# A change to a kernel

A Trainium2 kernel in raw Bass. Each change is traced through the code before it is run; then its result is given, and at the end why.

## The inputs

From the reference program:

~~~python
kernel_name = 'mk_vit_tower_cls_d2_tok_img768_r4_f3ec01'
~~~

The reference program's inputs, by name, type and shape:

~~~text
x: float32 [16, 3, 96, 96]
cls_tok: float32 [1, 1, 192]
L0_tok_W_proj: float32 [192, 768]
L0_tok_b_proj: float32 [192]
L0_attn_w_qkv: float32 [576, 192]
L0_attn_b_qkv: float32 [576]
L0_attn_w_proj: float32 [192, 192]
L0_attn_b_proj: float32 [192]
L0_ffn_gate_w: float32 [192, 4]
L0_ffn_gate_b: float32 [4]
L0_ffn_gate_center: float32 [4]
L0_ffn_w1: float32 [4, 192, 768]
L0_ffn_b1: float32 [4, 768]
L0_ffn_w2: float32 [4, 768, 192]
L0_ffn_b2: float32 [4, 192]
L1_attn_w_qkv: float32 [192, 576]
L1_attn_w_proj: float32 [192, 192]
L1_attn_b_proj: float32 [192]
L1_ffn_scale: float32 [192]
L1_ffn_gate_w: float32 [16, 192]
L1_ffn_gate_b: float32 [16]
L1_ffn_w1: float32 [16, 192, 384]
L1_ffn_b1: float32 [16, 384]
L1_ffn_w2: float32 [16, 192, 192]
L1_ffn_b2: float32 [16, 192]
~~~

## The kernel

This version passes the check below. Parts that the changes do not touch are left out, as marked.

~~~python
from contextlib import ExitStack
import concourse.bass as bass
from concourse import mybir
F32 = mybir.dt.float32
F32R = mybir.dt.float32r
ALU = mybir.AluOpType
ACT = mybir.ActivationFunctionType
AX_X = mybir.AxisListType.X
P = 128
IMAGES = 16
PATCH = 16
SIDE = 6
CHANNELS = 3
EMBED = 192
REST = EMBED - P
SEQ = SIDE * SIDE + 1
TOKENS = IMAGES * SEQ
HALF = TOKENS // 2
HALF_IMAGES = IMAGES // 2
TILES = (TOKENS + P - 1) // P
LAST = TOKENS - (TILES - 1) * P
PATCH_CHUNKS = CHANNELS * PATCH * PATCH // P
HEADS = 12
HEAD = EMBED // HEADS
HEADS_A = P // HEAD
HEADS_B = HEADS - HEADS_A
TRIO = 3
TRIOS = HEADS // TRIO
VCOLS = TRIO * HEAD + TRIO
STACK = TRIO * SEQ
# ... lines 31 to 37 left out
UNITS = 3
# ... lines 39 to 44 left out
GROUPS = [[0, 1, 2], [3, 4, 5], [6, 7], [8, 9, 10], [11, 12, 13], [14, 15]]
EARLY = dict(ident=P, cos=HALF, sin=HALF, head=HEADS_A, trio=TRIO * HEAD, bqk=6, bv=2, bproj=EMBED)
# ... lines 47 to 51 left out
    at, out = 0, {}
# ... lines 53 to 56 left out
EARLY_AT, EARLY_N = places(EARLY)
# ... lines 58 to 66 left out
FFN0_N = 2 * HIDDEN0 + CHUNKS0 * EMBED
# ... lines 68 to 70 left out
def vit_tower(nc, x, w_embed, start, early, late, mult, att0, att1, ffn0, ffn1, v_dram, out):
    ctx = ExitStack()
    with ctx:
# ... lines 74 to 82 left out
        def keep(name, shape, dtype=F32):
# ... lines 84 to 89 left out
        def placed(at, *tensors):
            out_ = []
            for name, shape, dtype in tensors:
                t, at = here(name, shape, dtype, at)
                out_.append(t)
            return out_
# ... lines 96 to 99 left out
        x_hi = keep("x_hi", [P, TOKENS], F32R)
        x_lo = keep("x_lo", [P, TOKENS], F32R)
        x_rest = keep("x_rest", [P, TOKENS], F32R)
        ce = keep("ce", [P, EARLY_N])
# ... lines 104 to 116 left out
        one = keep("one", [P, 1])
# ... lines 118 to 131 left out
        r_split = region(2 * 2 * FFN0_N * 4)
        r_att_w = region(2 * ATT0_N * 4)
        r_att_raw = region(ATT0_N * 4)
# ... lines 135 to 137 left out
        vb = keep("vb", [STACK, IMAGES, TRIOS, VCOLS])
# ... lines 139 to 148 left out
        (a0,) = placed(r_att_w, ("a0", [P, 2, ATT0_N], F32R))
        (a1,) = placed(r_att_w, ("a1", [P, 2, ATT1_N], F32R))
        (f0_raw,) = placed(r_raw, ("f0_raw", [P, 2, FFN0_N], F32))
        (f1_raw,) = placed(r_raw, ("f1_raw", [P, 2, FFN1_N], F32))
        (f0,) = placed(r_split, ("f0", [P, 2, 2, FFN0_N], F32R))
        (f1,) = placed(r_split, ("f1", [P, 2, 2, FFN1_N], F32R))
        up1, down1 = f1[:, :, :, 0:UP1_N], f1[:, :, :, UP1_N:]
        turn1, turn2 = placed(r_work, ("turn1", [P, TOKENS], F32), ("turn2", [P, TOKENS], F32))
        o_sb, k_a, k_b, kb_a, kb_b, probs, probs_t, o_div, o_max = placed(
            r_work, ("o_sb", [SEQ, IMAGES, EMBED], F32), ("k_a", [P, TOKENS], F32), ("k_b", [REST, TOKENS], F32),
            ("kb_a", [P, IMAGES, HEADS_A, SEQ], F32), ("kb_b", [REST, IMAGES, HEADS_B, SEQ], F32),
# ... lines 160 to 166 stand in the diff
            r_work, ("glu", [P, 2, TOKENS], F32), ("act1", [P, 2, TOKENS], F32),
            ("lin", [P, 2, TOKENS], F32), ("prod", [P, TOKENS], F32), ("hid1", [P, 2, TOKENS], F32),
            ("hid1_hi", [P, 2 * UNITS, TOKENS], F32R), ("hid1_lo", [P, 2 * UNITS, TOKENS], F32R))
        (gate_bc,) = placed(r_att_w, ("gate_bc", [P, 4, TOKENS], F32))
        assert peak[0] <= nc.sbuf_usable_end, peak[0] - nc.sbuf_usable_end
        ps = ctx.enter_context(nc.psum_tensor("ps", [P, 8, 512], F32))
        def cut(tensor, at, name):
            return tensor[:, at[name][0]:at[name][1]]
        ident = cut(ce, EARLY_AT, "ident")
        def rows_of(t):
            return P if t < TILES - 1 else LAST
        def halves(ap):
            return ap.rearrange("p (a c) -> p a c", a=2)
        def token_out(t):
            return ps[0:rows_of(t), t // 2, (t % 2) * EMBED:(t % 2 + 1) * EMBED]
        last_out = ps[0:LAST, 2, 0:EMBED]
        def bank_of(tensor, k):
            if k == 2:
                return tensor[0:LAST, TILES - 1, :]
            return tensor[:, 2 * k:2 * k + 2, :].rearrange("p t c -> p (t c)")
        def bank_sums(k):
            return last_out if k == 2 else ps[:, k, 0:2 * EMBED]
        def features(lo, size):
            s = slice(lo, lo + size)
            return [(x_hi[:, s], 0, 0), (x_hi[:, s], 0, 1), (x_lo[:, s], 0, 0),
                    (x_rest[:, s], 1, 0), (x_rest[:, s], 1, 1)]
        wraw_in = [sem(f"wraw_in{c}") for c in range(2)]
        early_in, late_in, mult_in, att0_in, att1_in = (
            sem(s) for s in ("early_in", "late_in", "mult_in", "att0_in", "att1_in"))
        px_in = [sem(f"px_in{c}") for c in range(PATCH_CHUNKS)]
# ... lines 197 to 202 left out
        att_hi_ready, att_lo_ready, att1_hi_ready = sem("att_hi_ready"), sem("att_lo_ready"), sem("att1_hi_ready")
# ... lines 204 to 207 left out
        n_scaled = sem("n_scaled")
        y_ready, z_ready, shift_ready = sem("y_ready"), sem("z_ready"), sem("shift_ready")
        spread2_ready, factor_ready, sums_done = sem("spread2_ready"), sem("factor_ready"), sem("sums_done")
        turned, x_hi_ready, x_lo_ready = sem("turned"), sem("x_hi_ready"), sem("x_lo_ready")
        A = []
# ... lines 213 to 219 stand in the diff
        gate0_done, s0_raw, s0_ready, top0_ready, pick0_ready, left0_ready, chosen_ready = (
            sem(s) for s in ("gate0_done", "s0_raw", "s0_ready", "top0_ready", "pick0_ready", "left0_ready", "chosen_ready"))
        f0_hi_ready, f0_lo_ready, up0_done, hid0_ready, hid0_hi_ready, hid0_lo_ready, down0_done, y0_added, b2_added = (
            sem(s) for s in ("f0_hi_ready", "f0_lo_ready", "up0_done", "hid0_ready", "hid0_hi_ready",
# ... lines 224 to 236 left out
        def _(sp):
            for c in range(PATCH_CHUNKS):
                if c < 2:
                    cols = W_PARTS[c]
                    sp.dma_start(w_raw[:, cols, :], w_embed[:, cols, :]).then_inc(wraw_in[c], 16)
                sp.dma_start(px_raw[:, c, :], x[c]).then_inc(px_in[c], 16)
            sp.dma_start(a0_raw[:], att0).then_inc(att0_in, 16)
            sp.dma_start(start_rows[:], start).then_inc(start_in, 16)
# ... lines 245 to 277 stand in the diff
                    sp.dma_start(f1_raw[:, q, :], ffn1[bass.ds(i * 2 + q, 1)].rearrange("a p c -> (a p) c")
                                 ).then_inc(f1_in[q], 16)
            for k in range(2):
                sp.wait_ge(result_ready, k + 1)
                sp.dma_start(out[k * 2 * P:(k + 1) * 2 * P, :].rearrange("(t p) c -> p t c", p=P), n[:, 2 * k:2 * k + 2, :]
                             ).then_inc(out_done, 16)
            sp.wait_ge(result_ready, 3)
            sp.dma_start(out[4 * P:TOKENS, :], n[0:LAST, 4, :]).then_inc(out_done, 16)
            sp.wait_ge(out_done, 48)
        @block.gpsimd
        def _(pool):
            def power(stage):
                for k, (lo, hi) in enumerate(PARTS):
                    if stage == 3:
                        pool.wait_ge(spread2_ready, k + 1)
                        pool.tensor_tensor(factor[:, lo:hi], spread2[:, lo:hi], minus_half[:, lo:hi], ALU.pow).then_inc(factor_ready, 1)
                    pool.wait_ge(spread_ready, len(PARTS) * stage + k + 1)
                    pool.tensor_tensor(rstd[:, lo:hi], spread[:, lo:hi], minus_half[:, lo:hi], ALU.pow).then_inc(rstd_ready, 1)
# ... lines 296 to 299 left out
            def keys_rest(layer):
                s = A[layer]
                pool.wait_ge(s["k_ready"], 2)
                for b in range(0, IMAGES, HALF_IMAGES):
                    kk = k_b[:, b * SEQ:(b + HALF_IMAGES) * SEQ].rearrange("p (b k) -> p b k", k=SEQ)
                    pool.tensor_tensor(
# ... lines 306 to 309 left out
                        ALU.mult).then_inc(s["keys_pool"], 1)
            def split(raw, hi, lo, hi_sem, hi_count, lo_sem):
                pool.tensor_tensor(hi, raw, one[:, 0:1].broadcast_to(list(raw.shape)), ALU.mult).then_inc(hi_sem, 1)
                pool.wait_ge(hi_sem, hi_count)
                pool.tensor_tensor(lo, raw, hi.bitcast(F32), ALU.subtract).then_inc(lo_sem, 1)
# ... lines 315 to 322 left out
            trio = cut(ce, EARLY_AT, "trio")[0:STACK].rearrange("p (j d) -> p j d", d=HEAD)[:, :, 0:1]
            pool.tensor_copy(vb[:, :, :, TRIO * HEAD:].rearrange("p b g j -> p (b g) j"),
                             trio.rearrange("p j d -> p d j").broadcast_to([STACK, IMAGES * TRIOS, TRIO])
# ... lines 326 to 328 left out
            bias_rows(0, cut(ce, EARLY_AT, "bproj"))
            keys_rest(0)
            pool.wait_ge(mult_hi_ready, 1)
            pool.tensor_tensor(cm_lo[:], cm_raw[:, 0:MULT_SPLIT], cm_hi[:, 0:MULT_SPLIT].bitcast(F32),
                               ALU.subtract).then_inc(mult_lo_ready, 1)
            for e in range(EXPERTS0):
# ... lines 335 to 340 stand in the diff
                if e == 1:
                    power(1)
            pool.wait_ge(att1_in, 16)
            pool.wait_ge(A[0]["proj_done"], 3)
            split(a1_raw[:], a1[:, 0, :], a1[:, 1, :], att1_hi_ready, 1, att_lo_ready)
            power(2)
            bias_rows(2, cut(cl, LATE_AT, "bproj1"))
            keys_rest(1)
            pool.wait_ge(down0_done, EXPERTS0 * CHUNKS0)
            def split_pair(q, i):
# ... lines 351 to 354 left out
                split(f1_raw[:, q, 0:UP1_N], up1[:, q, 0, :], up1[:, q, 1, :], up1_hi,
                      q + 1 if first else i * 2 + (q + 1), up1_lo)
                if not first:
                    pool.wait_ge(down1_done, i * (2 * UNITS) + UNITS * (q - 1))
                split(f1_raw[:, q, UP1_N:], down1[:, q, 0, :], down1[:, q, 1, :], down1_hi,
                      q + 1 if first else i * 2 + (q + 1), down1_lo)
            split_pair(0, 0)
            split_pair(1, 0)
            power(3)
            pool.wait_ge(y_ready, TILES)
            pool.tensor_tensor(h[:], h[:], y[:], ALU.add).then_inc(h_biased, 1)
            with pool.Fori(1, PAIRS // 2) as i:
                split_pair(0, i)
                split_pair(1, i)
        @block.tensor
        def _(pe):
            def mm(o, lhs, rhs, start, stop):
                return pe.matmul(o, lhs, rhs, start=start, stop=stop, skip_group_check=True)
            def stay_busy(products, bank=7):
                for _ in range(products):
                    mm(ps[:, bank, 0:EMBED], one[:, 0:1].broadcast_to([P, P]), one[:, 0:1].broadcast_to([P, EMBED]), True, True)
            def turn_rows(stage):
# ... lines 377 to 379 left out
                for lo, hi, bank in ((0, 3, 3), (3, TILES, 4)):
                    for t in range(lo, hi):
# ... lines 382 to 391 left out
                        rest = pe.transpose(ps[0:REST, bank + 2, at:at + m], n[0:m, t, P:EMBED], ident[0:m, 0:m])
                    rest.then_inc(turned, 1)
            def features_ready(stage, hf, k):
                if k == 0:
                    pe.wait_ge(x_hi_ready, 4 * stage + 1 + 2 * hf)
                if k == 2:
                    pe.wait_ge(x_lo_ready, 4 * stage + 1 + 2 * hf)
                if k == 3:
                    pe.wait_ge(x_lo_ready, 4 * stage + 2 + 2 * hf)
            def rows_product(w, chunk_at, ready, signal):
                for t in range(TILES):
# ... lines 403 to 405 left out
                    for k, (stat, c, part) in enumerate(passes):
                        at = chunk_at[c]
                        last = mm(token_out(t), stat, w[:, part, at:at + EMBED], k == 0, k == len(passes) - 1)
                    if t % 2 or t == TILES - 1:
                        last.then_inc(signal, 1)
            def attention(layer, w, chunk, units):
                s = A[layer]
                stage = 2 * layer
                pe.wait_ge(att_lo_ready, layer + 1)
                def queries_keys(u, hf):
                    if u >= 2 and hf == 0:
                        pe.wait_ge(s["k_ready"] if layer else s["qk_read"], u - 1)
                    for k, (mov, c, part) in enumerate(features(hf * HALF, HALF)):
                        if u == 0:
                            if k == 0:
                                pe.wait_ge(x_lo_ready, 4 * stage + 1 + 2 * hf)
                            features_ready(stage, hf, k)
# ... lines 423 to 440 stand in the diff
                def scores(g):
                    group = GROUPS[g]
                    m = SEQ * len(group)
                    bank = 3 + g % 2
                    if g in (0, len(GROUPS) // 2):
                        hf = int(g > 0)
                        pe.wait_ge(s["q_ready"], 6 + 2 * hf)
                        pe.wait_ge(s["keys_act"], HEADS_A * (1 + hf))
                        pe.wait_ge(s["keys_pool"], 1 + hf)
                    if g == 1:
                        pe.wait_ge(s["q_ready"], 8)
                    if g >= 2:
                        pe.wait_ge(s["s_read"], g - 1)
# ... lines 454 to 456 left out
                    for j, b in enumerate(group):
                        last = j == len(group) - 1
                        mm(ps[0:m, bank, 0:HEADS_A * SEQ], qz_a[:, b, 0:m],
                           kb_a[:, b, :, :].rearrange("p h k -> p (h k)"), not layer and j == 0, last)
                        done = mm(ps[0:m, bank, HEADS_A * SEQ:HEADS * SEQ], qz_b[:, b, 0:m],
                                  kb_b[:, b, :, :].rearrange("p h k -> p (h k)"), False, last)
                    done.then_inc(s["s_done"], 1)
                def turn_probs(g):
                    m = SEQ * len(GROUPS[g])
                    pe.wait_ge(s["p_ready"], g + 1)
                    if g >= 2:
                        pe.wait_ge(s["pt_ready"], g - 1)
                    for r in range(TRIOS):
                        last = pe.transpose(ps[0:STACK, 5 + g % 2, r * STACK:r * STACK + m],
                                            probs[0:m, g % 2, r * TRIO:(r + 1) * TRIO, :].rearrange("p h k -> p (h k)"),
                                            ident[0:m, 0:m])
                    last.then_inc(s["pt_done"], 1)
                def values(g):
                    pe.wait_ge(s["v_ready"], GROUPS[g][-1] // 2 + 1)
                    if g == 0:
                        pe.wait_ge(ones_ready, 1)
                    pe.wait_ge(s["pt_ready"], g + 1)
                    if g >= 2:
                        pe.wait_ge(s["o_ready"], g - 1)
                    for j, b in enumerate(GROUPS[g]):
                        bank, at = OUT_BANKS[g % 2][j // 2], (j % 2) * TRIOS * VCOLS
                        for r in range(TRIOS):
                            last = mm(ps[0:SEQ, bank, at + r * VCOLS:at + (r + 1) * VCOLS],
                                      probs_t[:, g % 2, r, j * SEQ:(j + 1) * SEQ], vb[:, b, r, :], True, True)
                    last.then_inc(s["o_done"], 1)
                def turn_outputs(k):
                    hf, rest = divmod(k, 2)
                    m, cols = (REST, slice(P, EMBED)) if rest else (P, slice(0, P))
                    if k == 0:
                        pe.wait_ge(s["o_ready"], len(GROUPS) // 2)
                    if k == 2:
                        pe.wait_ge(s["o_ready"], len(GROUPS))
                    pe.wait_ge(s["pt_ready"] if rest else s["s_read"], len(GROUPS) - 1 + hf)
                    for i in range(HALF_IMAGES):
                        last = pe.transpose(ps[0:m, 3 + 2 * rest + hf, i * SEQ:(i + 1) * SEQ],
                                            o_sb[:, hf * HALF_IMAGES + i, cols], ident[0:SEQ, 0:SEQ])
                    last.then_inc(s["ot_done"], 1)
                groups = len(GROUPS)
# ... lines 500 to 505 stand in the diff
                        turn_probs(g - 1)
                    if g == groups + 1:
                        turn_outputs(1)
                    if g >= 2:
# ... lines 510 to 514 left out
            def gates(stage, name, experts):
                pe.wait_ge(mult_lo_ready, 1)
                for hf in range(2):
                    for k, (mov, c, part) in enumerate(features(hf * HALF, HALF)):
                        features_ready(stage, hf, k)
                        at = MULT_AT[name][0] + c * experts
                        last = mm(ps[0:experts, hf, 0:HALF], (cm_hi, cm_lo)[part][:, at:at + experts], mov, k == 0, k == 4)
                    last.then_inc(rows_done, 1)
            def turn_scores(layer, experts, signal):
                pe.wait_ge(rows_ready, 2 * (layer + 1))
                for t in range(TILES):
                    m = rows_of(t)
                    last = pe.transpose(ps[0:m, 7, t * experts:(t + 1) * experts], score_rows[0:experts, t * P:t * P + m],
                                        ident[0:experts, 0:experts])
                last.then_inc(signal, 1)
# ... lines 530 to 534 left out
            def down(hi, lo, w_hi, w_lo, first, stop, before=None, signal=None, tile_by_tile=False):
                passes = list(enumerate(((hi, w_hi), (hi, w_lo), (lo, w_hi))))
                order = [(t, p) for t in range(TILES) for p in passes] if signal or tile_by_tile else [(t, p) for p in passes for t in range(TILES)]
                for t, (k, (stat, w)) in order:
                    if before:
                        before(t, k)
                    last = mm(token_out(t), stat[:, t * P:t * P + rows_of(t)], w,
                              first and k == 0 and t % 2 == 0, stop and k == 2)
                    if signal and k == 2 and t % 2:
                        last.then_inc(signal, 1)
# ... lines 545 to 547 left out
            for c in range(PATCH_CHUNKS):
# ... lines 549 to 556 left out
                last = down(px_hi[:, c, :], px_lo[:, c, :], w_split[:, 0, c, :], w_split[:, 1, c, :], c == 0, c == PATCH_CHUNKS - 1,
                            before=chunk_ready, signal=embed_done if c == PATCH_CHUNKS - 1 else None)
            last.then_inc(embed_done, 1)
# ... lines 560 to 563 left out
            def up0(u):
# ... lines 565 to 569 left out
                for hf in range(2):
                    for k, (mov, ch, part) in enumerate(features(hf * HALF, HALF)):
                        at = ch * HIDDEN0 + c * P
                        last = mm(ps[:, 3 + 2 * (u % 2) + hf, 0:HALF], f0[:, e % 2, part, at:at + P], mov, k == 0, k == 4)
                last.then_inc(up0_done, 1)
# ... lines 575 to 593 left out
            def turn_gates():
                pe.wait_ge(gate_ready, 1)
                for t in range(TILES):
                    m = rows_of(t)
                    last = pe.transpose(ps[0:EXPERTS1, t // 4, (t % 4) * P:(t % 4) * P + m], gate[0:m, t, :], ident[0:m, 0:m])
# ... lines 599 to 610 left out
            def up1_unit(q, col, bank, signal, between=None):
                for hf in range(2):
                    if hf and between:
                        between()
                    for k, (mov, ch, part) in enumerate(features(hf * HALF, HALF)):
                        at = ch * 2 * UNITS * P + col * P
                        last = mm(ps[:, bank + hf, 0:HALF], up1[:, q, part, at:at + P], mov, k == 0, k == 4)
# ... lines 618 to 624 left out
            def two_pairs(i):
                first = isinstance(i, int)
                for slot in range(2 * UNITS):
                    q, u = divmod(slot, UNITS)
                    unit = i * (2 * UNITS) + slot
                    pair = i * 2 + q
                    if u == 0:
                        pe.wait_ge(up1_lo, pair + 1)
# ... lines 633 to 655 left out
                    if not (first and slot < UNITS):
                        if u == 0:
                            pe.wait_ge(down1_lo, pair)
# ... lines 659 to 664 left out
            for u in range(1, UNITS):
                hi, at = hid1_hi[:, UNITS + u, :], u * EMBED
# ... lines 667 to 673 left out
            for u in range(1, UNITS):
                lo, at, stop = hid1_lo[:, UNITS + u, :], u * EMBED, u == UNITS - 1
                if u == 1:
                    pe.wait_ge(hid1_lo_ready, UNITS * PAIRS - 1)
                for t in range(TILES):
                    if stop and t in (0, 2):
                        pe.wait_ge(last_lo, t // 2 + 1)
                    last = mm(token_out(t), lo[:, t * P:t * P + rows_of(t)], down1[:, 1, 0, at:at + EMBED], False, stop)
                    if stop and t % 2:
                        last.then_inc(sums_done, 1)
                last.then_inc(down1_done, 1)
        @block.scalar
        def _(act):
            def copy(o, i):
                return act.activation(o, i, ACT.Copy)
            def load_table(function):
                act.activation(table_sink[:], one[:], function)
            def feature_hi(stage):
                for k, (bank, lo, hi) in enumerate(TURNED):
                    act.wait_ge(turned, 4 * stage + k + 1)
                    m, dst = (REST, x_rest) if k % 2 else (P, x_hi)
                    copy(dst[0:m, lo:hi], ps[0:m, bank, 0:hi - lo]).then_inc(x_hi_ready, 1)
            def attention(layer):
                s = A[layer]
                if layer == 0:
                    act.wait_ge(att_lo_ready, 1)
# ... lines 700 to 709 stand in the diff
                                   ACT.Copy, scale=ce[:, EARLY_AT["head"][0] + hd:EARLY_AT["head"][0] + hd + 1]).then_inc(s["keys_act"], 1)
                def soften(g):
                    m = SEQ * len(GROUPS[g])
                    act.wait_ge(s["s_read"], g + 1)
                    act.activation(probs[0:m, g % 2], probs[0:m, g % 2], ACT.Exp, scale=SCALE).then_inc(s["p_ready"], 1)
                def keep_turned(g):
                    m = SEQ * len(GROUPS[g])
                    act.wait_ge(s["pt_done"], g + 1)
                    if g >= 2:
                        act.wait_ge(s["o_done"], g - 1)
                    copy(probs_t[:, g % 2, :, 0:m],
                         ps[0:STACK, 5 + g % 2, 0:TRIOS * STACK].rearrange("p (r c) -> p r c", c=STACK)[:, :, 0:m]
                         ).then_inc(s["pt_ready"], 1)
# ... lines 723 to 727 left out
                for k in range(4):
                    hf, rest = divmod(k, 2)
# ... lines 730 to 733 left out
                    if layer:
                        copy(dst, src).then_inc(s["ot_hi"], 1)
                    else:
                        at = EARLY_AT["bv"][0] + rest
                        act.activation(dst, src, ACT.Identity, bias=ce[0:m, at:at + 1]).then_inc(s["ot_hi"], 1)
            def keep_rows(layer, experts):
                for hf in range(2):
                    act.wait_ge(rows_done, 2 * layer + hf + 1)
                    copy(score_rows[0:experts, hf * HALF:(hf + 1) * HALF], ps[0:experts, hf, 0:HALF]).then_inc(rows_ready, 1)
            for c in range(PATCH_CHUNKS):
                if c < 2:
                    act.wait_ge(wraw_in[c], 16)
                    copy(w_split[:, 0, W_PARTS[c]], w_raw[:, W_PARTS[c]]).then_inc(px_hi_ready, 1)
                act.wait_ge(px_in[c], 16)
                copy(px_hi[:, c, :], px_raw[:, c, :]).then_inc(px_hi_ready, 1)
            act.wait_ge(att0_in, 16)
            copy(a0[:, 0, :], a0_raw[:]).then_inc(att_hi_ready, 1)
            act.wait_ge(mult_in, 16)
            copy(cm_hi[:], cm_raw[:]).then_inc(mult_hi_ready, 1)
# ... lines 753 to 788 left out
            def two_pairs(i):
                first = isinstance(i, int)
                for slot in range(2 * UNITS):
                    q, u = divmod(slot, UNITS)
                    unit = i * (2 * UNITS) + slot
                    pair = i * 2 + q
# ... lines 795 to 851 left out
        def _(dve):
            sub, add, mult = ALU.subtract, ALU.add, ALU.mult
            def tt(o, a, b, op):
                return dve.tensor_tensor(o, a, b, op)
            def norm(stage, add_bank):
# ... lines 857 to 863 left out
                def part_spread(k):
                    lo, hi = PARTS[k]
                    dve.wait_ge(moments_ready, TILES * stage + hi)
                    if stage == 3:
                        dve.tensor_scalar(spread2[:, lo:hi], var[:, lo:hi], 1.0 + EPS, EPS * EPS, mult, add).then_inc(spread2_ready, 1)
                    dve.tensor_scalar(spread[:, lo:hi], var[:, lo:hi], EPS, None, add).then_inc(spread_ready, 1)
                def scaled(t):
                    if stage == 3:
                        dve.wait_ge(late_in, 16)
                        dve.scalar_tensor_tensor(out=n[:, t, :], in0=h[:, t, :], scalar=moments[:, t, 0:1],
                                                 in1=cut(cl, LATE_AT, "scale"), op0=sub, op1=mult).then_inc(z_ready, 1)
                def row(t):
                    k = t // 2
                    if stage == 3:
# ... lines 878 to 881 left out
                        dve.tensor_scalar(n[:, t, :], n[:, t, :], factor[:, t:t + 1], None, mult).then_inc(n_ready, 1)
                    else:
                        dve.wait_ge(rstd_ready, len(PARTS) * stage + k + 1)
                        dve.tensor_scalar(n[:, t, :], h[:, t, :], moments[:, t, 0:1], rstd[:, t:t + 1], sub, mult).then_inc(n_ready, 1)
# ... lines 886 to 911 left out
                if stage == 3:
                    dve.wait_ge(rstd_ready, len(PARTS) * (stage + 1))
                    dve.scalar_tensor_tensor(out=shift[:], in0=mean, scalar=-1.0, in1=rstd[:], op0=mult, op1=mult).then_inc(shift_ready, 1)
            def feature_lo(stage):
                for k, (bank, lo, hi) in enumerate(TURNED):
                    dve.wait_ge(x_hi_ready, 4 * stage + k + 1)
                    m = REST if k % 2 else P
                    hi_part = (x_rest if k % 2 else x_hi)[0:m, lo:hi]
                    dst = x_rest[REST:P, lo:hi] if k % 2 else x_lo[:, lo:hi]
                    tt(dst, ps[0:m, bank, 0:hi - lo], hi_part.bitcast(F32), sub).then_inc(x_lo_ready, 1)
            def diagonal(qz, b, groups, each):
                whole = qz[:, b:b + groups * each, :]
                steps = [list(p) for p in whole.ap]
                return bass.AP(whole.tensor, whole.offset,
                               [steps[0], [each * STACK, groups], [STACK + SEQ, each], [1, SEQ]])
            def place(ap, b, groups, each):
                return ap[:, b * SEQ:(b + groups * each) * SEQ].rearrange("p (g j k) -> p g j k", g=groups, k=SEQ)
# ... lines 929 to 940 stand in the diff
                    def rotate(p):
                        if p == 1:
                            dve.wait_ge(s["k_ready"], 1)
                        for k, (dst, table) in enumerate(((turn1, cos), (turn2, sin))):
                            u = 2 * p + k
                            dve.wait_ge(s["qk_done"], u + 1)
                            dve.scalar_tensor_tensor(
                                out=halves(dst[:]), in0=ps[:, 3 + 2 * k:5 + 2 * k, 0:HALF],
                                scalar=ce[:, EARLY_AT["bqk"][0] + u:EARLY_AT["bqk"][0] + u + 1], in1=table,
                                op0=add, op1=mult).then_inc(s["qk_read"], 1)
# ... lines 951 to 953 left out
                    tt(k_a[:], turn1[:], turn2[:], add).then_inc(s["k_ready"], 1)
                    rotate(1)
                    tt(k_b[:], turn1[REST:P, :], turn2[REST:P, :], add).then_inc(s["k_ready"], 1)
                    for hf in range(2):
                        for b, g, e in ((hf * 8, 2, 3), (hf * 8 + 6, 1, 2)):
                            tt(diagonal(qz_b, b, g, e), place(turn1[0:REST, :], b, g, e), place(turn2[0:REST, :], b, g, e), add
                               ).then_inc(s["q_ready"], 1)
                    dve.wait_ge(s["q_ready"], 4)
                    for hf in range(2):
                        part = slice(hf * HALF, (hf + 1) * HALF)
                        for k, (dst, table) in enumerate(((turn1, cos), (turn2, sin))):
                            at = EARLY_AT["bqk"][0] + 4 + k
                            dve.wait_ge(s["q_done"], 2 * hf + k + 1)
                            dve.scalar_tensor_tensor(out=dst[:, part], in0=ps[:, 3 + 2 * k + hf, 0:HALF], scalar=ce[:, at:at + 1],
                                                     in1=table[:, hf, :], op0=add, op1=mult).then_inc(s["q_read"], 1)
                        dve.wait_ge(s["q_read"], 2 * hf + 2)
                        for b, g, e in ((hf * 8, 2, 3), (hf * 8 + 6, 1, 2)):
                            tt(diagonal(qz_a, b, g, e), place(turn1[:], b, g, e), place(turn2[:], b, g, e), add
                               ).then_inc(s["q_ready"], 1)
                else:
# ... lines 974 to 977 left out
                    for hf in range(2):
                        for b, g, e in ((0, 2, 3), (6, 1, 2)):
                            dve.tensor_copy(diagonal(qz_b, hf * 8 + b, g, e), place(ps[0:REST, 5 + hf, 0:HALF], b, g, e)
                                            ).then_inc(s["q_ready"], 1)
                    for hf in range(2):
                        dve.wait_ge(s["q_done"], hf + 1)
                        for b, g, e in ((0, 2, 3), (6, 1, 2)):
                            dve.tensor_copy(diagonal(qz_a, hf * 8 + b, g, e), place(ps[:, 3 + hf, 0:HALF], b, g, e)
                                            ).then_inc(s["q_ready"], 1)
                def center(g):
                    m = SEQ * len(GROUPS[g])
                    sc = ps[0:m, 3 + g % 2, 0:HEADS * SEQ].rearrange("p (h k) -> p h k", k=SEQ)
                    dve.wait_ge(s["s_done"], g + 1)
                    dve.tensor_reduce(o_max[0:m, g % 2, :], sc, AX_X, ALU.max).then_inc(s["max_ready"], 1)
                    dve.wait_ge(s["max_ready"], g + 1)
                    if g >= 2:
                        dve.wait_ge(s["pt_done"], g - 1)
                    tt(probs[0:m, g % 2], sc, o_max[0:m, g % 2, :].unsqueeze(2).broadcast_to([m, HEADS, SEQ]), sub
                       ).then_inc(s["s_read"], 1)
                def divide(g):
# ... lines 998 to 1002 left out
                    for k, (j, cnt) in enumerate(parts):
                        o = ps[0:SEQ, OUT_BANKS[g % 2][k], 0:cnt * TRIOS * VCOLS].rearrange("p (r c) -> p r c", c=VCOLS)
                        ins = dve.reciprocal(o_div[:, j:j + cnt].rearrange("p b r t -> p (b r) t"), o[:, :, TRIO * HEAD:])
                    ins.then_inc(s["div_ready"], 1)
                    dve.wait_ge(s["div_ready"], g + 1)
                    for k, (j, cnt) in enumerate(parts):
                        o = ps[0:SEQ, OUT_BANKS[g % 2][k], 0:cnt * TRIOS * VCOLS].rearrange("p (r c) -> p r c", c=VCOLS)
                        b = group[0] + j
                        ins = tt(o_sb[:, b:b + cnt, :].rearrange("p b (r t d) -> p (b r) t d", t=TRIO, d=HEAD),
                                 o[:, :, 0:TRIO * HEAD].rearrange("p r (t d) -> p r t d", d=HEAD),
# ... lines 1013 to 1024 stand in the diff
                    hf, rest = divmod(k, 2)
                    dve.wait_ge(s["ot_hi"], k + 1)
                    m = REST if rest else P
                    cols = slice(hf * HALF, (hf + 1) * HALF)
                    src = ps[0:m, 3 + 2 * rest + hf, 0:HALF]
                    hi_part = (x_rest if rest else x_hi)[0:m, cols].bitcast(F32)
                    dst = x_rest[REST:P, cols] if rest else x_lo[:, cols]
                    if layer:
                        tt(dst, src, hi_part, sub).then_inc(s["ot_lo"], 1)
# ... lines 1034 to 1037 left out
            def add_output(layer):
                def add_bank(k):
                    if k == 0:
                        dve.wait_ge(h_biased, layer + 1)
                    dve.wait_ge(A[layer]["proj_done"], k + 1)
                    tt(bank_of(h, k), bank_sums(k), bank_of(h, k), add).then_inc(h_ready, 1)
                return add_bank
            dve.memset(h[:, TILES - 1, :], 0.0).then_inc(h_blank, 1)
            for c in range(PATCH_CHUNKS):
                if c < 2:
                    dve.wait_ge(px_hi_ready, 2 * c + 1)
                    tt(w_split[:, 1, W_PARTS[c]], w_raw[:, W_PARTS[c]], w_split[:, 0, W_PARTS[c]].bitcast(F32), sub).then_inc(px_lo_ready, 1)
                dve.wait_ge(px_hi_ready, c + min(c, 1) + 2)
                tt(px_lo[:, c, :], px_raw[:, c, :], px_hi[:, c, :].bitcast(F32), sub).then_inc(px_lo_ready, 1)
            dve.wait_ge(att_hi_ready, 1)
            tt(a0[:, 1, :], a0_raw[:], a0[:, 0, :].bitcast(F32), sub).then_inc(att_lo_ready, 1)
            dve.wait_ge(start_in, 16)
            dve.wait_ge(h_blank, 1)
            def add_start(k):
                dve.wait_ge(embed_done, k + 1)
                tt(bank_of(h, k), bank_sums(k), bank_of(start_rows, k), add).then_inc(h_ready, 1)
# ... lines 1059 to 1063 left out
            def shifted(raw, experts, dst, bias, sem_):
                for lo, hi, m in ((0, 4, P), (4, 5, LAST)):
                    tt(dst[0:m, lo:hi, 0:experts], raw[0:m, lo * experts:hi * experts].rearrange("p (t e) -> p t e", e=experts),
                       bias[0:m].unsqueeze(1).broadcast_to([m, hi - lo, experts]), add).then_inc(sem_, 1)
# ... lines 1068 to 1077 left out
            def choose():
# ... lines 1079 to 1082 left out
                tt(s0[:, :, 0:EXPERTS0], s0[:, :, 0:EXPERTS0],
                   cut(cl, LATE_AT, "center").unsqueeze(1).broadcast_to([P, TILES, EXPERTS0]), sub).then_inc(s0_ready, 1)
                first_ones(s0, pick0, s0_left, 1, s0_ready, 1, top0_ready, pick0_ready, left0_ready)
                tt(chosen[:], s0_left[:, :, 0:EXPERTS0], s0[:, :, 0:EXPERTS0], ALU.not_equal).then_inc(chosen_ready, 1)
# ... lines 1087 to 1091 left out
            def hidden0_lo(u):
                dve.wait_ge(hid0_hi_ready, u + 1)
                tt(hid0_lo[:, u % 4, :], hid0[:, u % 2, :], hid0_hi[:, u % 4, :].bitcast(F32), sub).then_inc(hid0_lo_ready, 1)
# ... lines 1095 to 1158 left out
            def clip(slot, count):
                dve.wait_ge(lin_read, count)
                part = lin[:, slot % 2, :]
                dve.tensor_scalar(part, part, LIMIT + 1.0, 1.0 - LIMIT, ALU.min, ALU.max).then_inc(lin_ready, 1)
            def hidden(slot, count):
# ... lines 1164 to 1166 left out
                tt(prod[:], lin[:, slot % 2, :], act1[:, slot % 2, :], mult).then_inc(prod_ready, 1)
                dve.wait_ge(prod_ready, count)
            def weigh(slot, pair):
                q, u = divmod(slot, UNITS)
                dve.wait_ge(bc_ready, pair * 4 + (2 if u == 0 else 4))
                tt(hid1[:, slot % 2, :], prod[:], gate_bc[:, (0, 1, 2 + q)[u], :], mult).then_inc(hid1_ready, 1)
            def hidden_lo(slot, count):
                dve.wait_ge(hid1_hi_ready, count)
                tt(hid1_lo[:, slot, :], hid1[:, slot % 2, :], hid1_hi[:, slot, :].bitcast(F32), sub).then_inc(hid1_lo_ready, 1)
# ... lines 1176 to 1210 left out
            for cols in parts:
                tt(prod[:, cols], lin[:, 1, cols], act1[:, 1, cols], mult).then_inc(last_prod, 1)
            dve.wait_ge(bc_ready, 4 * PAIRS)
            for hf, cols in enumerate(parts):
                dve.wait_ge(last_prod, hf + 1)
                tt(hid1[:, 1, cols], prod[:, cols], gate_bc[:, 3, cols], mult).then_inc(last_hid, 1)
            hidden_lo(slot - 1, units - 1)
            for hf, cols in enumerate(parts):
                dve.wait_ge(last_hi, hf + 1)
                tt(hid1_lo[:, slot, cols], hid1[:, 1, cols], hid1_hi[:, slot, cols].bitcast(F32), sub).then_inc(last_lo, 1)
            dve.wait_ge(h_biased, 3)
            for k in range(3):
# ... lines 1223 to 1226 left out
                tt(bank_of(n, k), bank_sums(k), bank_of(h, k), add).then_inc(result_ready, 1)
TURNED = [(3, 0, 3 * P), (5, 0, 3 * P), (4, 3 * P, TOKENS), (6, 3 * P, TOKENS)]
OUT_BANKS = [(7, 0), (1, 2)]
BUSY_AT_START = 6
BUSY = [12, 5, 9, 8]
# ... lines 1232 to 1238 stand in the diff
           L0_ffn_w2, L0_ffn_b2, L1_attn_w_qkv, L1_attn_w_proj, L1_attn_b_proj, L1_ffn_scale,
           L1_ffn_gate_w, L1_ffn_gate_b, L1_ffn_w1, L1_ffn_b1, L1_ffn_w2, L1_ffn_b2):
    import numpy as np
    import concourse.bacc as bacc
    from concourse.bass_utils import run_bass_kernel_spmd
# ... lines 1244 to 1263 left out
    cos, sin = (np.tile(t, (P // HEAD, HALF_IMAGES)) for t in (cos, sin))
    part = np.arange(P)
    head = (part[:, None] // HEAD == np.arange(HEADS_A)[None, :]).astype(f32)
    trio = (part[:, None] // SEQ == np.arange(TRIO * HEAD)[None, :] // HEAD).astype(f32)
    turn = np.arange(EMBED).reshape(HEADS, 2, HEAD // 2)[:, ::-1].reshape(-1)
    w_qkv, b_qkv = arr["L0_attn_w_qkv"], arr["L0_attn_b_qkv"]
    q0, k0 = np.arange(P), EMBED + np.arange(P)
# ... lines 1271 to 1277 stand in the diff
    bv = np.stack([bv[:P], np.concatenate([bv[P:], bv[P:]])], axis=1)
    att0 = np.concatenate([chunked(w_qkv.T[:, cols0]).reshape(P, -1),
                           chunked(arr["L0_attn_w_proj"].T).reshape(P, -1)], axis=1)
    cols1 = np.concatenate([k0, rest, q0, v_cols])
    att1 = np.concatenate([chunked(arr["L1_attn_w_qkv"][:, cols1]).reshape(P, -1),
                           chunked(arr["L1_attn_w_proj"]).reshape(P, -1)], axis=1)
    early = np.concatenate([np.eye(P, dtype=f32), cos, sin, head, trio, bqk, bv,
                            rows(arr["L0_attn_b_proj"])], axis=1)
    ffn0 = np.stack([
        np.concatenate([chunked(arr["L0_ffn_w1"][e]).reshape(P, -1),
# ... lines 1288 to 1292 left out
        for lo in (0, EMBED):
            out_ += [a[..., lo:lo + P], b[..., lo:lo + P], a[..., lo + P:lo + EMBED], b[..., lo + P:lo + EMBED]]
        return np.concatenate(out_, axis=-1)
# ... lines 1296 to 1315 left out
    mult = np.concatenate([chunked(arr["L0_ffn_gate_w"]).reshape(P, -1), chunked(arr["L1_ffn_gate_w"].T).reshape(P, -1),
# ... lines 1317 to 1322 left out
    v_dram = nc.dram_tensor("values_by_rows", (TOKENS, EMBED), F32, kind="Internal").ap()
    vit_tower(nc, v_dram=v_dram, out=out, **args)
    r = run_bass_kernel_spmd(nc, [{f"in_{k}": v for k, v in given.items()}], core_ids=[0])
    return r.results[0]["out_0"].reshape(IMAGES, SEQ, EMBED)
~~~

## The check

Each version is built for the chip and then run in the instruction-level simulator with its race detector on. The run must end, and the outputs must be finite and agree with the reference within bounds. A version can fail by a data race, a semaphore race, a deadlock, NaN or inf, wrong values, a read of memory that it has not written, or a refusal by the build. The simulator fills memory that was never written with NaN and refuses most reads of bytes that still belong to an earlier tile. The race detector takes semaphore waits and drains, with what follows from them, as order. Queue order serves between TensorE's matmuls and transposes, except in the row-tile case below; on another engine it does not order a compute instruction's write after an earlier compute instruction's read, whatever the distance. It also counts as data races, when nothing orders them, two engines on one PSUM bank and 32-partition quadrant, reads included; two matmuls from different row tiles of one tiling mode into one bank and quadrant; and two Pool instructions in which different Q7 cores both read or both write the same 16 partitions, the cores being counted from each operand's start partition. A wait on an engine's compute instruction covers its earlier compute instructions. Most reads of SBUF or PSUM bytes last written under another tensor's name are refused, padding included.

## Change 1, to the kernel above

~~~diff
--- before.py
+++ after.py
@@ -160,7 +160,6 @@
             ("probs", [STACK, 2, HEADS, SEQ], F32), ("probs_t", [STACK, 2, TRIOS, STACK], F32),
             ("o_div", [SEQ, 3, TRIOS, TRIO], F32),
             ("o_max", [STACK, 2, HEADS], F32))
-        v_rows, v3 = placed(r_att_raw, ("v_rows", [P, TILES, EMBED], F32), ("v3", [STACK, IMAGES, TRIOS * HEAD], F32))
         hid0, hid0_hi, hid0_lo = placed(r_work, ("hid0", [P, 2, TOKENS], F32),
                                         ("hid0_hi", [P, 4, TOKENS], F32R), ("hid0_lo", [P, 4, TOKENS], F32R))
         glu, act1, lin, prod, hid1, hid1_hi, hid1_lo = placed(
@@ -213,7 +212,7 @@
         for layer in range(2):
             A.append({s: sem(f"{s}{layer}") for s in (
                 "qk_done", "qk_read", "q_done", "q_read", "k_ready", "q_ready", "keys_act", "keys_pool",
-                "v_done", "v_kept", "v_stored", "v_back", "v_ready", "s_done", "max_ready", "s_read", "p_ready", "pt_done", "pt_ready",
+                "v_done", "v_ready", "s_done", "max_ready", "s_read", "p_ready", "pt_done", "pt_ready",
                 "o_done", "div_ready", "o_ready", "ot_done", "ot_hi", "ot_lo", "proj_done")})
         last_added = sem("last_added")
         rows_done, rows_ready = sem("rows_done"), sem("rows_ready")
@@ -245,33 +244,18 @@
             sp.dma_start(ce[:], early).then_inc(early_in, 16)
             sp.dma_start(cm_raw[:], mult).then_inc(mult_in, 16)
             sp.dma_start(cl[:], late).then_inc(late_in, 16)
-            def values_about(s):
-                for k in range(3):
-                    sp.wait_ge(s["v_kept"], k + 1)
-                    if k < 2:
-                        sp.dma_start(v_dram[2 * k * P:2 * (k + 1) * P, :].rearrange("(t p) c -> p t c", p=P),
-                                     v_rows[:, 2 * k:2 * k + 2, :]).then_inc(s["v_stored"], 16)
-                    else:
-                        sp.dma_start(v_dram[4 * P:TOKENS, :], v_rows[0:LAST, 4, :]).then_inc(s["v_stored"], 16)
-                sp.wait_ge(s["v_stored"], 48)
-                for j in range(TRIO):
-                    sp.dma_start(v3[j * SEQ:(j + 1) * SEQ], v_dram[:, j * TRIOS * HEAD:(j + 1) * TRIOS * HEAD]
-                                 .rearrange("(b k) c -> k b c", k=SEQ)).then_inc(s["v_back"], 16)
             for e in range(EXPERTS0):
                 if e == 0:
                     sp.wait_ge(px_lo_ready, PATCH_CHUNKS + 2)
                 if e >= 2:
                     sp.wait_ge(f0_lo_ready, e - 1)
                 sp.dma_start(f0_raw[:, e % 2, :], ffn0[e]).then_inc(f0_in[e % 2], 16)
-                if e == 0:
-                    values_about(A[0])
                 if e == 2:
-                    sp.wait_ge(A[0]["v_ready"], HALF_IMAGES)
+                    sp.wait_ge(att_lo_ready, 1)
                     sp.dma_start(a1_raw[:], att1).then_inc(att1_in, 16)
             sp.wait_ge(f0_lo_ready, EXPERTS0)
             for q in range(2):
                 sp.dma_start(f1_raw[:, q, :], ffn1[q]).then_inc(f1_in[q], 16)
-            values_about(A[1])
             with sp.Fori(1, PAIRS // 2) as i:
                 for q in range(2):
                     sp.wait_ge(down1_lo, i * 2 + (q - 1))
@@ -335,6 +319,7 @@
                 pool.wait_ge(f0_in[e % 2], 16 * (e // 2 + 1))
                 if e == 0:
                     pool.wait_ge(embed_done, 3)
+                    pool.wait_ge(A[0]["q_ready"], 8)
                 if e >= 2:
                     pool.wait_ge(down0_done, CHUNKS0 * (e - 1))
                 split(f0_raw[:, e % 2, :], f0[:, e % 2, 0, :], f0[:, e % 2, 1, :], f0_hi_ready, e + 1, f0_lo_ready)
@@ -423,18 +408,23 @@
                         at = c * chunk + u * P
                         last = mm(ps[:, 3 + 2 * (u % 2) + hf, 0:HALF], w[:, part, at:at + P], mov, k == 0, k == 4)
                     return last
-                def make_values():
-                    for t in range(TILES):
-                        for k, (stat, c, part) in enumerate(features(t * P, rows_of(t))):
+                def make_values(pair):
+                    if pair >= len(VALUE_BANKS):
+                        pe.wait_ge(s["v_ready"], pair - len(VALUE_BANKS) + 1)
+                    bank = VALUE_BANKS[pair % len(VALUE_BANKS)]
+                    for j in range(2):
+                        lo = (2 * pair + j) * SEQ
+                        for k, (stat, c, part) in enumerate(features(lo, SEQ)):
                             at = c * chunk + units * P
-                            last = mm(token_out(t), stat, w[:, part, at:at + EMBED], k == 0, k == 4)
-                        if t % 2 or t == TILES - 1:
-                            last.then_inc(s["v_done"], 1)
+                            last = mm(ps[0:STACK, bank, j * EMBED:(j + 1) * EMBED],
+                                      stat.unsqueeze(1).broadcast_to([P, TRIO, SEQ]), w[:, part, at:at + EMBED], k == 0, k == 4)
+                    last.then_inc(s["v_done"], 1)
                 first_q = QK[layer].index("q")
                 for u in range(first_q):
                     queries_keys(u, 0)
                     queries_keys(u, 1).then_inc(s["qk_done"], 1)
-                make_values()
+                for pair in range(len(VALUE_BANKS)):
+                    make_values(pair)
                 for hf in range(2):
                     for u in range(first_q, units):
                         queries_keys(u, hf).then_inc(s["q_done"], 1)
@@ -500,6 +490,9 @@
                 for g in range(groups + 2):
                     if g < groups:
                         scores(g)
+                    if g < 2:
+                        make_values(2 * g + len(VALUE_BANKS))
+                        make_values(2 * g + len(VALUE_BANKS) + 1)
                     if g == groups:
                         turn_outputs(0)
                     if 1 <= g <= groups:
@@ -700,10 +693,6 @@
                 load_table(ACT.Exp)
                 act.wait_ge(s["k_ready"], 1)
                 for k in range(2 * HEADS_A):
-                    if k == KEYS_FIRST[layer]:
-                        for bank in range(3):
-                            act.wait_ge(s["v_done"], bank + 1)
-                            copy(bank_of(v_rows, bank), bank_sums(bank)).then_inc(s["v_kept"], 1)
                     hf, hd = divmod(k, HEADS_A)
                     images = slice(hf * HALF_IMAGES, (hf + 1) * HALF_IMAGES)
                     act.activation(kb_a[:, images, hd, :], k_a[:, hf * HALF:(hf + 1) * HALF].rearrange("p (b k) -> p b k", k=SEQ),
@@ -929,12 +918,11 @@
             def attention(layer):
                 s = A[layer]
                 def spread_values(i):
-                    trio = cut(ce, EARLY_AT, "trio")[0:STACK].rearrange("p (j d) -> p j d", d=HEAD)
-                    shape = [STACK, 2 * TRIOS, TRIO, HEAD]
-                    dve.wait_ge(s["v_back"], 48)
-                    tt(vb[:, 2 * i:2 * i + 2, :, 0:TRIO * HEAD].rearrange("p b g (j d) -> p (b g) j d", d=HEAD),
-                       v3[:, 2 * i:2 * i + 2, :].rearrange("p b (g d) -> p (b g) d", d=HEAD).unsqueeze(2).broadcast_to(shape),
-                       trio.unsqueeze(1).broadcast_to(shape), mult).then_inc(s["v_ready"], 1)
+                    trio = cut(ce, EARLY_AT, "trio")[0:STACK].unsqueeze(1).broadcast_to([STACK, 2 * TRIOS, TRIO * HEAD])
+                    dve.wait_ge(s["v_done"], i + 1)
+                    tt(vb[:, 2 * i:2 * i + 2, :, 0:TRIO * HEAD].rearrange("p b g c -> p (b g) c"),
+                       ps[0:STACK, VALUE_BANKS[i % len(VALUE_BANKS)], 0:2 * EMBED].rearrange("p (x c) -> p x c", c=TRIO * HEAD),
+                       trio, mult).then_inc(s["v_ready"], 1)
                 if layer == 0:
                     cos = cut(ce, EARLY_AT, "cos").unsqueeze(1).broadcast_to([P, 2, HALF])
                     sin = cut(ce, EARLY_AT, "sin").unsqueeze(1).broadcast_to([P, 2, HALF])
@@ -1013,12 +1001,14 @@
                                  o_div[:, j:j + cnt].rearrange("p b r t -> p (b r) t").unsqueeze(3)
                                  .broadcast_to([SEQ, cnt * TRIOS, TRIO, HEAD]), mult)
                     ins.then_inc(s["o_ready"], 1)
+                for i in range(len(VALUE_BANKS)):
+                    spread_values(i)
                 for g in range(len(GROUPS) + 2):
                     if g < len(GROUPS):
                         center(g)
-                    if 1 <= g <= HALF_IMAGES // 2:
-                        spread_values(2 * g - 2)
-                        spread_values(2 * g - 1)
+                    if g < 2:
+                        spread_values(2 * g + len(VALUE_BANKS))
+                        spread_values(2 * g + len(VALUE_BANKS) + 1)
                     if g >= 2:
                         divide(g - 2)
                 for k in range(4):
@@ -1232,7 +1222,7 @@
 BUSY_BEFORE_OUTPUTS = 4
 W_PARTS = [slice(0, 1), slice(1, PATCH_CHUNKS)]
 PARTS = [(0, 2), (2, 4), (4, TILES)]
-KEYS_FIRST = [HEADS_A - 2, HEADS_A - 2]
+VALUE_BANKS = [0, 1, 2, 7]
 GATE_ROWS = 32 + EXPERTS1
 def kernel(x, cls_tok, L0_tok_W_proj, L0_tok_b_proj, L0_attn_w_qkv, L0_attn_b_qkv, L0_attn_w_proj,
            L0_attn_b_proj, L0_ffn_gate_w, L0_ffn_gate_b, L0_ffn_gate_center, L0_ffn_w1, L0_ffn_b1,
@@ -1271,7 +1261,7 @@
     rest = np.concatenate([np.arange(P, EMBED), EMBED + np.arange(P, EMBED)])
     t2 = np.concatenate([turn, EMBED + turn])
     units0 = [k0, t2[k0], rest, t2[rest], q0, t2[q0]]
-    v_cols = 2 * EMBED + np.arange(EMBED).reshape(TRIOS, TRIO, HEAD).transpose(1, 0, 2).reshape(-1)
+    v_cols = 2 * EMBED + np.arange(EMBED)
     cols0 = np.concatenate(units0 + [v_cols])
     bqk = np.stack([b_qkv[u] for u in units0], axis=1)
     bv = b_qkv[2 * EMBED:]
~~~

### Trace

1. The diff, hunk by hunk.
- `v_rows` and `v3` leave `r_att_raw`.
- Semaphores `v_kept`, `v_stored` and `v_back` go.
- SP loses `values_about`, and the `a1_raw` load waits on `att_lo_ready` instead of `v_ready`.
- Pool waits for `q_ready` 8 before the first `f0` split.
- `make_values(pair)` writes 111 rows of banks 0, 1, 2, 7. Four pairs come before the queries, and two more in each of g=0 and g=1.
- ACT loses the copies to `v_rows`.
- DVE `spread_values` reads PSUM. Four calls come before the group loop, and two more in each of g=0 and g=1.
- `KEYS_FIRST` becomes `VALUE_BANKS`, and `v_cols` takes natural order.

2. Counts. PE makes pairs 0-3, then 4, 5 at g=0 and 6, 7 at g=1. That is eight `v_done` increments, covering 16 images. DVE spreads 0-3, then 4, 5 and 6, 7, which is eight `v_ready` increments. `values(5)` asks `15 // 2 + 1` = 8. The counts agree.

3. Could the interleaving deadlock? Pair 4 waits `v_ready` 1, pair 5 waits 2, pair 6 waits 3 and pair 7 waits 4. All of these come from the first four spreads, which need only `v_done` 1-4. `center(0)` needs `scores(0)`, which PE issues before pair 4. Spreads 4 and 5 need pairs 4 and 5, which PE issues without needing `center(0)`. No cycle is found here.

4. Shape and layout. The stationary operand `[P, 3, 37]` has a zero middle step and supplies 111 output rows, so row j*37+k holds token k. The moving width is 192, and the two images fill columns 0-383 of a bank. Columns read as x=8 by c=48. With natural `v_cols`, feature r*48+j*16+d lands in trio r, column (j, d). The mask `part // 37 == c // 16` keeps token copy j. `vb` is viewed with b step 4*51 and g step 51, which merge to 8 by 48. The values are right in both layers, since `cols1` uses the same `v_cols`.

5. Accumulation. Each image finishes its five passes before the next begins. The second image's first pass clears the bank's written bits but not its data, as the Trainium skill's PSUM page states, so columns 0-191 survive. `tensor_tensor` has one PSUM input (`ps`) and one SBUF input (`trio`), and writes SBUF. That is legal for VectorE.

6. Could the `a1_raw` load overwrite live `a0_raw`? `att_lo_ready` 1 is raised by DVE's subtract from `a0_raw`, which itself waited for ACT's `att_hi_ready`. Both readers are behind the wait. Pool writes `a1` only after `proj_done` 3. Closed by those lines.

7. The new Pool wait: `q_ready` gets four increments from `qz_b` and four from `qz_a`, which is 8. These need `q_done` 4, and PE reaches the queries after pairs 0-3, none of which waits on `v_ready`. Pool's `keys_rest(0)` comes earlier in its stream. There is no deadlock. The `f0_raw` half 1 load now follows `px_lo_ready` 8 directly, where it formerly followed `values_about`; the map of `r_raw` is left out, so nothing more is claimed.

8. Reuse of banks among pairs. Pair 4 rewrites bank 0 after `v_ready` 1, pair 5 bank 1 after 2, pair 6 bank 2 after 3, and pair 7 bank 7 after 4. Each is the reader of the previous contents.

9. Banks against the outputs. `OUT_BANKS = [(7, 0), (1, 2)]`, so `values(0)` writes bank 7 for images 0 and 1, and bank 0 for image 2. Is every value read of those banks finished first? Its waits are `v_ready` >= `2 // 2 + 1` = 2, `ones_ready`, and `pt_ready` >= 1.

10. For bank 0 the last reader is `spread_values(4)`. PE at g=2 runs `turn_probs(1)` first, which waits `p_ready` 2, after `soften(1)`, after `s_read` 2 of `center(1)`. On DVE, spreads 4 and 5 precede `center(1)`, and a wait on DVE's instruction covers its earlier ones. Closed.

11. For bank 7 the last reader is `spread_values(7)`. DVE order is center(0), spread 4, spread 5, center(1), spread 6, spread 7, center(2). Spread 7 therefore comes after the `s_read` 2 increment. `scores(2)` waits only for `s_read` 1. `turn_probs(1)` reaches back to `s_read` 2, and `pt_ready` 1 comes from `keep_turned(0)`, which waits `pt_done` 1. `v_ready` 2 is met by the initial spreads. None of these printed waits includes the increment `v_ready` 8. Spread 7 itself waits on `v_done` 8, which orders it after pair 7's writes, but not before the next PE writer.

12. Could ACT's own order supply the edge? The loop calling `soften` and `keep_turned` is left out. An edge would exist only if `soften(2)` preceded `keep_turned(0)`, since `s_read` 3 belongs to `center(2)`. The printed waits of the two functions do not impose that. PE turns group g-1 right after scoring g, which fits `keep_turned(g - 1)` after `soften(g)`, and then no edge exists. Rows 0-36 written by `values(0)` and rows 0-110 read by spread 7 share quadrants 0 and 1 of bank 7.

13. `values(1)` on banks 1 and 2 runs at g=3, after `turn_probs(2)`, `p_ready` 3 and `s_read` 3 of `center(2)`. That is after spreads 5 and 6. Closed, so bank 7 is the only open one.

14. Layer 1 repeats the same sequence. Its spreads rewrite `vb` after layer 0's `o_done` chain has passed through DVE's `divide` and the projection, so that is ordered.

15. Weighing: arithmetic, counts and progress hold. The exposed place is `values(0)` writing PSUM bank 7 against `spread_values(7)` reading it, with no printed wait between them. The detector would count this whatever the timing. The remaining doubt is the unseen ACT loop order. The forecast is a data race on bank 7.

Verdict before the run: it fails with a data race (chance of passing: 32 in 100).

### Result

The version was refused by the build.

~~~text
AssertionError: matmul: the stationary operand (lhsT) lowers to [[592, 128], [0, 3], [1, 37]], which must be a [K, M] pattern with exactly one free dimension (got 3 dims including the partition dim); slice or rearrange lhsT so its free dims merge (the compiler back end: "RHS AP can only have one free dimension")
  line 554, in _: attention(0, a0, ATT0_CHUNK, len(QK0))
  line 427, in attention: make_values(pair)
  line 419, in make_values: last = mm(ps[0:STACK, bank, j * EMBED:(j + 1) * EMBED],
  line 357, in mm: return pe.matmul(o, lhs, rhs, start=start, stop=stop, skip_group_check=True)
~~~

## Trying a fix

The message refuses `lhsT` with pattern [[592, 128], [0, 3], [1, 37]]: 592 is the row of `x_hi`, 128 its partitions, 3 the zero-step copies, 37 the tokens. A stationary operand may have one free dimension, and steps 0 and 1 cannot merge. The `broadcast_to([P, TRIO, SEQ])` of `make_values` set it off; step 4 took it as legal. The repair must supply 111 contiguous columns per image. Output rows 37 and 74 are no legal tile starts, so three narrower products would not do. `x_rep` in `r_att_raw` holds two pairs: 2 * 3 * 2 * 111 * 4 = 5328 bytes, below the 7936 of the removed tensors. DVE refills a slot after `v_done`, so only two pairs precede the queries, and `a1_raw` must wait for `v_ready` 8. The bank 7 race of step 11 is closed by `values` waiting for `v_ready` 8.

~~~diff
--- before.py
+++ after.py
@@ -161,4 +161,5 @@
             ("o_div", [SEQ, 3, TRIOS, TRIO], F32),
             ("o_max", [STACK, 2, HEADS], F32))
+        (x_rep,) = placed(r_att_raw, ("x_rep", [P, REP_SLOTS * 3 * 2, STACK], F32R))
         hid0, hid0_hi, hid0_lo = placed(r_work, ("hid0", [P, 2, TOKENS], F32),
                                         ("hid0_hi", [P, 4, TOKENS], F32R), ("hid0_lo", [P, 4, TOKENS], F32R))
@@ -213,5 +214,5 @@
             A.append({s: sem(f"{s}{layer}") for s in (
                 "qk_done", "qk_read", "q_done", "q_read", "k_ready", "q_ready", "keys_act", "keys_pool",
-                "v_done", "v_ready", "s_done", "max_ready", "s_read", "p_ready", "pt_done", "pt_ready",
+                "v_rep", "v_done", "v_ready", "s_done", "max_ready", "s_read", "p_ready", "pt_done", "pt_ready",
                 "o_done", "div_ready", "o_ready", "ot_done", "ot_hi", "ot_lo", "proj_done")})
         last_added = sem("last_added")
@@ -252,5 +253,5 @@
                 sp.dma_start(f0_raw[:, e % 2, :], ffn0[e]).then_inc(f0_in[e % 2], 16)
                 if e == 2:
-                    sp.wait_ge(att_lo_ready, 1)
+                    sp.wait_ge(A[0]["v_ready"], HALF_IMAGES)
                     sp.dma_start(a1_raw[:], att1).then_inc(att1_in, 16)
             sp.wait_ge(f0_lo_ready, EXPERTS0)
@@ -412,11 +413,11 @@
                     if pair >= len(VALUE_BANKS):
                         pe.wait_ge(s["v_ready"], pair - len(VALUE_BANKS) + 1)
+                    pe.wait_ge(s["v_rep"], pair + 1)
                     bank = VALUE_BANKS[pair % len(VALUE_BANKS)]
                     for j in range(2):
-                        lo = (2 * pair + j) * SEQ
-                        for k, (stat, c, part) in enumerate(features(lo, SEQ)):
+                        for k, (which, c, part) in enumerate(((0, 0, 0), (0, 0, 1), (1, 0, 0), (2, 1, 0), (2, 1, 1))):
                             at = c * chunk + units * P
                             last = mm(ps[0:STACK, bank, j * EMBED:(j + 1) * EMBED],
-                                      stat.unsqueeze(1).broadcast_to([P, TRIO, SEQ]), w[:, part, at:at + EMBED], k == 0, k == 4)
+                                      x_rep[:, (pair % REP_SLOTS * 3 + which) * 2 + j, :], w[:, part, at:at + EMBED], k == 0, k == 4)
                     last.then_inc(s["v_done"], 1)
                 first_q = QK[layer].index("q")
@@ -424,9 +425,11 @@
                     queries_keys(u, 0)
                     queries_keys(u, 1).then_inc(s["qk_done"], 1)
-                for pair in range(len(VALUE_BANKS)):
+                for pair in range(REP_SLOTS):
                     make_values(pair)
                 for hf in range(2):
                     for u in range(first_q, units):
                         queries_keys(u, hf).then_inc(s["q_done"], 1)
+                for pair in range(REP_SLOTS, len(VALUE_BANKS)):
+                    make_values(pair)
                 def scores(g):
                     group = GROUPS[g]
@@ -463,5 +466,5 @@
                     last.then_inc(s["pt_done"], 1)
                 def values(g):
-                    pe.wait_ge(s["v_ready"], GROUPS[g][-1] // 2 + 1)
+                    pe.wait_ge(s["v_ready"], HALF_IMAGES)
                     if g == 0:
                         pe.wait_ge(ones_ready, 1)
@@ -924,4 +927,18 @@
                        ps[0:STACK, VALUE_BANKS[i % len(VALUE_BANKS)], 0:2 * EMBED].rearrange("p (x c) -> p x c", c=TRIO * HEAD),
                        trio, mult).then_inc(s["v_ready"], 1)
+                    if i + REP_SLOTS < HALF_IMAGES:
+                        repeat_features(i + REP_SLOTS)
+                def repeat_features(pair):
+                    lo = 2 * pair * SEQ
+                    for which, src in enumerate((x_hi, x_lo, x_rest)):
+                        at = (pair % REP_SLOTS * 3 + which) * 2
+                        ins = dve.tensor_copy(x_rep[:, at:at + 2, :].rearrange("p b (r k) -> p b r k", k=SEQ),
+                                              src[:, lo:lo + 2 * SEQ].bitcast(F32).rearrange("p (b k) -> p b k", k=SEQ)
+                                              .unsqueeze(2).broadcast_to([P, 2, TRIO, SEQ]))
+                    ins.then_inc(s["v_rep"], 1)
+                dve.wait_ge(att_lo_ready, layer + 1)
+                dve.wait_ge(x_lo_ready, 8 * layer + 4)
+                for pair in range(REP_SLOTS):
+                    repeat_features(pair)
                 if layer == 0:
                     cos = cut(ce, EARLY_AT, "cos").unsqueeze(1).broadcast_to([P, 2, HALF])
@@ -1224,4 +1241,5 @@
 PARTS = [(0, 2), (2, 4), (4, TILES)]
 VALUE_BANKS = [0, 1, 2, 7]
+REP_SLOTS = 2
 GATE_ROWS = 32 + EXPERTS1
 def kernel(x, cls_tok, L0_tok_W_proj, L0_tok_b_proj, L0_attn_w_qkv, L0_attn_b_qkv, L0_attn_w_proj,
~~~

Each stationary slice is now one contiguous run of 111. `v_rep` orders writes before the products, and `v_done` orders products before refills; the counts reach 8, with pairs 6 and 7 refilled before `center(1)`, so no cycle appears. Bank 7 has its wait. Remaining doubt: the earlier `f0_raw` and `f0` writes rest on left-out region maps, and the first fault hid every run-time check of the change. Chance of passing: 72 in 100.

The patched version passed the check.

The run confirms that the build takes the contiguous operand and that the patched order passes every check; it was not run on a chip. The patch cures the fault. It gives up the earlier `a1_raw` load and two of the four pairs ahead of the queries, and it adds 24 DVE copies per layer. The message asks for one free dimension, not for a contiguous one, so "must supply 111 contiguous columns" was stricter than the rule. That `r_att_raw` is otherwise free rests on left-out lines. The bank 7 wait was not tested alone.

## Why change 1 failed

The zero step alone is not what the build rejects. `stay_busy` passes `one[:, 0:1].broadcast_to([P, P])`, also a repeat, but with a single free dimension. Before the change the stationary operand was a plain slice of up to 128 tokens, and three DMAs filled `v3`, each with a different third of the columns.

For bank 7 the check's rule decides: a write and a read by two engines in one bank and quadrant need a wait between them.

On a chip. The build refuses this version, so no program exists and nothing reaches a chip.

The trace in hindsight. The forecast was wrong at step 4. It wrote that the operand `[P, 3, 37]` "has a zero middle step and supplies 111 output rows", and went straight to the values. Step 5 tested legality only for the accumulation and the DVE instruction, so the form of the new matmul operand was not checked.

The printed transposes hint at the required form: `probs` goes through `rearrange("p h k -> p (h k)")` over contiguous dimensions.

Steps 9 to 12 named a likely second fault, in bank 7, which rests on the order of the ACT loop that is left out. The refusal came before any run, so no run showed that race. The patched version does not have it: `values` now waits for `v_ready` of `HALF_IMAGES` = 8, which includes the read by `spread_values(7)`.

To carry over. When a change gives a matmul a broadcast or reshaped stationary operand, write out its step and count pairs and check that the free dimensions merge into one. A zero outer step over a contiguous inner run does not merge.
